# A change to a kernel

A Trainium2 kernel in Tile for eight cores. Each change is traced through the code before it is run; then its result is given, and at the end why.

## The reference

~~~python
import numpy as np
import jax
import jax.numpy as jnp
def _softmax(x, axis=-1):
    return jax.nn.softmax(x, axis=axis)
def _gelu(x):
    return jax.nn.gelu(x, approximate=True)
def _silu(x):
    return jax.nn.silu(x)
def _sigmoid(x):
    return jax.nn.sigmoid(x)
def _layernorm(x, axis=-1, eps=1e-05):
    m = jnp.mean(x, axis=axis, keepdims=True)
    v = jnp.var(x, axis=axis, keepdims=True)
    return (x - m) / jnp.sqrt(v + eps)
def _scatter_add(tgt, idx, src, axis=0):
    return tgt.at[idx].add(src)
def _segment_sum(src, seg, n):
    return jax.ops.segment_sum(src, seg, n)
kernel_name = 'mk_macaron_d1_jaxref_r2_50e679'
def setup_float32(seed: int=0):
    np.random.seed(seed)
    _w = jnp.asarray
    def _L0_attn_setup():
        import jax, jax.numpy as jnp
        import numpy as np
        DIM = 512
        HEADS = 16
        HEAD_DIM = DIM // HEADS
        K = 13
        NS = K // 2
        SCALE = HEAD_DIM ** (-0.5)
        key = jax.random.key(0)
        ks = jax.random.split(key, 5)
        B, L = (2, 2048)
        x = jax.random.normal(ks[0], (B, L, DIM), jnp.float32)
        qkv_w = jax.random.normal(ks[1], (3 * DIM, DIM), jnp.float32) * 0.02
        qkv_b = jnp.zeros((3 * DIM,), jnp.float32)
        rpb = jax.random.normal(ks[2], (HEADS, 2 * K - 1), jnp.float32) * 0.02
        proj_w = jax.random.normal(ks[3], (DIM, DIM), jnp.float32) * 0.02
        proj_b = jnp.zeros((DIM,), jnp.float32)
        return dict(x=x, qkv_w=qkv_w, qkv_b=qkv_b, rpb=rpb, proj_w=proj_w, proj_b=proj_b)
    _L0_attn_in = _L0_attn_setup()
    def _L0_ffn_setup():
        import jax, jax.numpy as jnp
        import numpy as np
        BLOCK_SIZE = 32
        FP6_E2M3_MAX = 7.5
        def _build_fp6_e2m3_grid():
            vals = set()
            for bits in range(64):
                s = bits >> 5 & 1
                e = bits >> 3 & 3
                m = bits & 7
                v = m / 8.0 if e == 0 else (1.0 + m / 8.0) * 2.0 ** (e - 1)
                vals.add(-v if s else v)
            return np.array(sorted(vals), dtype=np.float32)
        _GRID = jnp.asarray(_build_fp6_e2m3_grid())
        def _nearest_on_grid(x, grid):
            idx = jnp.clip(jnp.searchsorted(grid, x), 0, grid.shape[0] - 1)
            idx_lo = jnp.maximum(idx - 1, 0)
            v_hi = grid[idx]
            v_lo = grid[idx_lo]
            return jnp.where(jnp.abs(x - v_lo) <= jnp.abs(x - v_hi), v_lo, v_hi)
        def _mx_quantize(t, eps=1e-30):
            rows, K = t.shape
            blocks = t.reshape(rows, K // BLOCK_SIZE, BLOCK_SIZE)
            scales = jnp.maximum(jnp.max(jnp.abs(blocks), axis=-1) / FP6_E2M3_MAX, eps)
            q = _nearest_on_grid(blocks / scales[..., None], _GRID)
            return (q, scales)
        key = jax.random.key(0)
        k1, k2, k3 = jax.random.split(key, 3)
        x = jax.random.normal(k1, (8, 4096, 512), dtype=jnp.float32)
        weight = jax.random.normal(k2, (512, 512), dtype=jnp.float32) * 0.02
        bias = jax.random.normal(k3, (512,), dtype=jnp.float32) * 0.02
        return {'x': x, 'weight': weight, 'bias': bias}
    _L0_ffn_in = _L0_ffn_setup()
    _d = {'L0_attn_x': _L0_attn_in['x'], 'L0_attn_qkv_w': _L0_attn_in['qkv_w'], 'L0_attn_qkv_b': _L0_attn_in['qkv_b'], 'L0_attn_rpb': _L0_attn_in['rpb'], 'L0_attn_proj_w': _L0_attn_in['proj_w'], 'L0_attn_proj_b': _L0_attn_in['proj_b'], 'L0_ffn_weight': _L0_ffn_in['weight'], 'L0_ffn_bias': _L0_ffn_in['bias']}
    _x0 = _d['L0_attn_x']
    _d['L0_attn_x'] = jax.random.normal(jax.random.fold_in(jax.random.key(0), 1), (4, 4096, 512), dtype=_x0.dtype)
    del _x0
    return _d
def reference_float32(L0_attn_x, L0_attn_qkv_w, L0_attn_qkv_b, L0_attn_rpb, L0_attn_proj_w, L0_attn_proj_b, L0_ffn_weight, L0_ffn_bias):
    def _L0_attn_ref(x, qkv_w, qkv_b, rpb, proj_w, proj_b):
        import jax, jax.numpy as jnp
        import numpy as np
        DIM = 512
        HEADS = 16
        HEAD_DIM = DIM // HEADS
        K = 13
        NS = K // 2
        SCALE = HEAD_DIM ** (-0.5)
        B, L, C = x.shape
        qkv = (x @ qkv_w.T + qkv_b).reshape(B, L, 3, HEADS, HEAD_DIM).transpose(2, 0, 3, 1, 4)
        q, k, v = (qkv[0] * SCALE, qkv[1], qkv[2])
        i = jnp.arange(L)
        ni = jnp.clip(i - NS, 0, L - K)
        pi = NS + jnp.where(i < NS, NS - i, 0) + jnp.where(i + NS >= L, L - i - 1 - NS, 0)
        j = jnp.arange(K)
        nbr = ni[:, None] + j[None, :]
        bidx = pi[:, None] + j[None, :]
        kg = k[:, :, nbr, :]
        vg = v[:, :, nbr, :]
        attn = jnp.einsum('bhld,bhlkd->bhlk', q, kg) + rpb[:, bidx][None]
        attn = jax.nn.softmax(attn, axis=-1)
        out = jnp.einsum('bhlk,bhlkd->bhld', attn, vg)
        out = out.transpose(0, 2, 1, 3).reshape(B, L, C)
        return out @ proj_w.T + proj_b
    def _L0_ffn_ref(x, weight, bias):
        import jax, jax.numpy as jnp
        import numpy as np
        BLOCK_SIZE = 32
        FP6_E2M3_MAX = 7.5
        def _build_fp6_e2m3_grid():
            vals = set()
            for bits in range(64):
                s = bits >> 5 & 1
                e = bits >> 3 & 3
                m = bits & 7
                v = m / 8.0 if e == 0 else (1.0 + m / 8.0) * 2.0 ** (e - 1)
                vals.add(-v if s else v)
            return np.array(sorted(vals), dtype=np.float32)
        _GRID = jnp.asarray(_build_fp6_e2m3_grid())
        def _nearest_on_grid(x, grid):
            idx = jnp.clip(jnp.searchsorted(grid, x), 0, grid.shape[0] - 1)
            idx_lo = jnp.maximum(idx - 1, 0)
            v_hi = grid[idx]
            v_lo = grid[idx_lo]
            return jnp.where(jnp.abs(x - v_lo) <= jnp.abs(x - v_hi), v_lo, v_hi)
        def _mx_quantize(t, eps=1e-30):
            rows, K = t.shape
            blocks = t.reshape(rows, K // BLOCK_SIZE, BLOCK_SIZE)
            scales = jnp.maximum(jnp.max(jnp.abs(blocks), axis=-1) / FP6_E2M3_MAX, eps)
            q = _nearest_on_grid(blocks / scales[..., None], _GRID)
            return (q, scales)
        batch_shape = x.shape[:-1]
        in_features = x.shape[-1]
        x2 = x.astype(jnp.float32).reshape(-1, in_features)
        w2 = weight.astype(jnp.float32)
        xq, xs = _mx_quantize(x2)
        wq, ws = _mx_quantize(w2)
        xd = (xq * xs[..., None]).reshape(x2.shape)
        wd = (wq * ws[..., None]).reshape(w2.shape)
        out = xd @ wd.T + bias
        return out.reshape(*batch_shape, -1)
    x = L0_attn_x
    x = x + 0.5 * _L0_ffn_ref(_layernorm(x, axis=-1), L0_ffn_weight, L0_ffn_bias)
    x = x + _L0_attn_ref(_layernorm(x, axis=-1), L0_attn_qkv_w, L0_attn_qkv_b, L0_attn_rpb, L0_attn_proj_w, L0_attn_proj_b)
    x = x + 0.5 * _L0_ffn_ref(_layernorm(x, axis=-1), L0_ffn_weight, L0_ffn_bias)
    return x
_drawn_inputs = setup_float32
def setup_float32(seed=0):
    import zlib
    import numpy as np
    out = dict(_drawn_inputs(seed))
    spreads = {'L0_attn_qkv_b': (0.0, 0.1), 'L0_attn_proj_b': (0.0, 0.1)}
    factors = {'L0_attn_rpb': 48.072, 'L0_ffn_bias': 3.017}
    for name, (base, spread) in spreads.items():
        noise = np.random.default_rng([zlib.crc32(name.encode()), seed]).standard_normal(out[name].shape)
        drawn = base * np.exp(spread * noise) if base else spread * noise
        out[name] = jnp.asarray(drawn.astype(out[name].dtype))
    for name, factor in factors.items():
        out[name] = (out[name] * factor).astype(out[name].dtype)
    return out
def setup_inputs():
    return {k: jnp.asarray(v).astype(jnp.bfloat16) for k, v in setup_float32(0).items()}
def reference(**inputs):
    out = reference_float32(**{k: v.astype(jnp.float32) for k, v in inputs.items()})
    return jax.tree.map(lambda v: v.astype(jnp.bfloat16), out)
~~~

## The kernel

This version passes the check below.

~~~python
import concourse.bass as bass
from concourse import mybir
from concourse.libnrt import PhysicalAddress, get_dma_mask_from_physical, logical_to_physical_core_id
from concourse.masks import make_identity
A = mybir.AluOpType
F32 = mybir.dt.float32
BF = mybir.dt.bfloat16
I16 = mybir.dt.int16
ET = mybir.EngineType
ACT = mybir.ActivationFunctionType
AX = mybir.AxisListType.X
NTOK = 16384
OWN = 2048
HALO = 6
LOC = OWN + 2 * HALO
QH = 52
QP = 2 * QH
NB = 10
KPAD = 2092
QPAD = NB * 2 * QP
SCALE = 32 ** -0.5
EPS = 1e-5
def input_shard_spec():
    return {}
def kernel(tc, ins, outs):
    nc = tc.nc
    xin = ins["L0_attn_x"].rearrange("b l d -> (b l) d")
    wqkv, bqkv = ins["L0_attn_qkv_w"], ins["L0_attn_qkv_b"]
    rpb, wp, bp = ins["L0_attn_rpb"], ins["L0_attn_proj_w"], ins["L0_attn_proj_b"]
    wf, bf = ins["L0_ffn_weight"], ins["L0_ffn_bias"]
    out = outs[0].rearrange("b l d -> (b l) d")
    pid = nc.partition_id()
    import contextlib
    with contextlib.ExitStack() as es:
        ec = es.enter_context
        const = ec(tc.sbuf_pool(name="const", bufs=1))
        big = ec(tc.sbuf_pool(name="big", bufs=1))
        wk = ec(tc.sbuf_pool(name="wk", bufs=2))
        wa = ec(tc.sbuf_pool(name="wa", bufs=3))
        w4 = ec(tc.sbuf_pool(name="w4", bufs=4))
        sm = ec(tc.sbuf_pool(name="sm", bufs=6))
        cp = ec(tc.sbuf_pool(name="cp", bufs=4))
        xld = ec(tc.sbuf_pool(name="xld", bufs=5))
        pmm = ec(tc.psum_pool(name="pmm", bufs=2))
        ptr = ec(tc.psum_pool(name="ptr", bufs=2))
        psS = ec(tc.psum_pool(name="psS", bufs=2))
        pso = ec(tc.psum_pool(name="pso", bufs=2))
        def perm_view(ap):
            return ap.rearrange("p (b j) -> p j b", b=16)
        def jb(ap):
            return ap.rearrange("p (j b) -> p j b", b=16)
        ec(tc.manual_schedule(engines={ET.Pool}))
        gath = nc.dram_tensor("gath", [8, 8, 128, 1024], BF)
        xnT = big.tile([128, 4, KPAD], BF, name="xnT")
        QT = big.tile([128, 4, QPAD], BF, name="QT")
        KT = big.tile([128, 4, KPAD], BF, name="KT")
        aT = QT
        x1 = big.tile([128, 16, 512], BF, name="x1")
        x1h = big.tile([128, 512], BF, name="x1h")
        nc.gpsimd.memset(xnT[:, :, LOC:KPAD], 0.0)
        nc.gpsimd.memset(QT[:, :, OWN:QPAD], 0.0)
        nc.gpsimd.memset(KT[:, :, LOC:KPAD], 0.0)
        wfn = QT[:, :, 512:1024]
        for rt in range(4):
            nc.sync.dma_start(out=wfn[:, rt, :], in_=wf[:, :].rearrange("(b j) i -> j b i", j=32)[8 * rt:8 * rt + 8])
        xcur = {}
        def load_x(g):
            t = xld.tile([128, 2, 512], BF, name="xs")
            nc.sync.dma_start(out=t[:], in_=xin[bass.ds(pid * OWN + 256 * g, 256), :].rearrange("(p t) d -> p t d", t=2))
            xcur[g] = t
        load_x(0)
        xh = big.tile([12, 512], BF, name="xh")
        nc.sync.dma_start(out=xh[0:6, :], in_=xin[bass.ds((pid + 7) % 8 * OWN + (OWN - 6), 6), :])
        nc.sync.dma_start(out=xh[6:12, :], in_=xin[bass.ds((pid + 1) % 8 * OWN, 6), :])
        load_x(1)
        load_x(2)
        wqn = {}
        def load_wq(c):
            wqn[c] = KT[:, :, 512 * c:512 * c + 512]
            nc.scalar.dma_start(out=wqn[c], in_=wqkv[512 * c:512 * c + 512, :].rearrange("(t p) d -> p t d", p=128))
        load_wq(0)
        bq = const.tile([128, 12], BF, name="bq")
        nc.scalar.dma_start(out=bq[:], in_=bqkv[:].rearrange("(t p) -> p t", p=128))
        brq = const.tile([1, 512], BF, name="brq")
        nc.scalar.dma_start(out=brq[:], in_=bqkv[0:512].unsqueeze(0))
        rp = const.tile([16, 25], BF, name="rp")
        nc.scalar.dma_start(out=rp[:], in_=rpb[:, :])
        brow = const.tile([128, 2, 512], BF, name="brow")
        nc.scalar.dma_start(out=brow[:, 0, :], in_=bf[:].unsqueeze(0).broadcast_to([128, 512]))
        nc.scalar.dma_start(out=brow[:, 1, :], in_=bp[:].unsqueeze(0).broadcast_to([128, 512]))
        load_wq(1)
        load_wq(2)
        wpn = QT[:, :, 0:512]
        for rt in range(4):
            nc.sync.dma_start(out=wpn[:, rt, :], in_=wp[:, :].rearrange("(b j) i -> j b i", j=32)[8 * rt:8 * rt + 8])
        ident = const.tile([128, 128], BF, name="ident")
        make_identity(nc, ident[:])
        mhalf = const.tile([128, 1], F32, name="mhalf")
        nc.vector.memset(mhalf[:], -0.5)
        bqf = const.tile([128, 12], F32, name="bqf")
        nc.vector.tensor_copy(bqf[:], bq[:])
        hb = const.tile([128, 512], BF, name="hb")
        NV = 3
        vbuf = []
        for i in range(NV):
            vb = big.tile([128, 16, 33], BF, name=f"vb{i}")
            nc.gpsimd.memset(vb[:, :, 32:33], 1.0)
            vbuf.append(vb)
        NE = 6
        ebuf = []
        en = [0]
        for i in range(NE):
            eb = big.tile([128, 428], BF, name=f"eb{i}")
            nc.gpsimd.memset(eb[:, 416:428], 1.0)
            ebuf.append(eb)
        tmid = big.tile([128, 4, 4, QH], BF, name="tmid")
        tfull = big.tile([128, 4, 4, 6], BF, name="tfull")
        tfirst = big.tile([128, 4, 4, QH], BF, name="tfirst")
        tlast = big.tile([128, 4, 4, QH], BF, name="tlast")
        def tables():
            N = 128
            scr = [nc.dram_tensor(f"scr{k}", [16, 64, N], BF) for k in range(2)]
            er = const.tile([16, 2, N], BF, name="er")
            nc.gpsimd.memset(er[:], 0.0)
            exr = const.tile([16, 25], BF, name="exr")
            nc.scalar.activation(exr[:], rp[:], ACT.Exp)
            rev = const.tile([16, 25], BF, name="rev")
            for idx in range(25):
                nc.gpsimd.tensor_copy(rev[:, 24 - idx:25 - idx], exr[:, idx:idx + 1])
            nc.gpsimd.tensor_copy(er[:, 0, 0:1], rev[:, 18:19])
            nc.gpsimd.tensor_copy(er[:, 0, N - 12:N], rev[:, 6:18])
            nc.gpsimd.tensor_copy(er[:, 1, 0:7], rev[:, 18:25])
            nc.gpsimd.tensor_copy(er[:, 1, N - 18:N], rev[:, 0:18])
            for k in range(2):
                nc.sync.dma_start(out=scr[k][:, :, :], in_=er[:, k, :].unsqueeze(1).broadcast_to([16, 64, N]))
            def toep(s, i0, n, j):
                flat = s[:, :, :].rearrange("h a n -> h (a n)")
                v = flat[:, 0:64 * (N - 1)].rearrange("h (p m) -> p h m", m=N - 1)
                return v[:, :, i0:i0 + n].rearrange("p (r j) m -> p r j m", j=4)[:, :, j, :]
            for j in range(4):
                for half in range(2):
                    nc.sync.dma_start(out=tmid[64 * half:64 * half + 64, j, :, :], in_=toep(scr[0], 0, QH, j))
                    nc.sync.dma_start(out=tfull[64 * half:64 * half + 64, j, :, :], in_=toep(scr[1], 14 * half, 6, j))
            pm = const.tile([128, 1], F32, name="pm")
            nc.gpsimd.memset(pm[:], 1.0)
            def keep(p0, lo, hi):
                nc.gpsimd.affine_select(out=pm[p0:p0 + 64, :], in_=pm[p0:p0 + 64, :], pattern=[[0, 1]], compare_op=A.is_ge,
                                        fill=0.0, base=-lo, channel_multiplier=1)
                nc.gpsimd.affine_select(out=pm[p0:p0 + 64, :], in_=pm[p0:p0 + 64, :], pattern=[[0, 1]], compare_op=A.is_ge,
                                        fill=0.0, base=hi, channel_multiplier=-1)
            keep(0, 6, 18)
            keep(64, 13, 25)
            return pm
        def tables2(pm):
            var = big.tile([128, 2, 16, 6], BF, name="var")
            nc.vector.tensor_scalar(var[:, 0, :, :], tfull[:].rearrange("p j r i -> p (j r) i"), pm[:, 0:1], None, A.mult)
            for half, i0 in ((0, 0), (1, 14)):
                nc.vector.tensor_copy(var[64 * half:64 * half + 64, 1, :, :],
                                      tmid[64 * half:64 * half + 64].rearrange("p j r i -> p (j r) i")[:, :, i0:i0 + 6])
            sel = big.tile([128, 16, 6], BF, name="sel")
            nc.sync.dma_start(out=sel[0:64, :, :], in_=var[0:64, bass.ds(pid % 2, 1), :, :].rearrange("p o c i -> p (o c) i"))
            nc.sync.dma_start(out=sel[64:128, :, :], in_=var[64:128, bass.ds((pid + 1) % 2, 1), :, :].rearrange("p o c i -> p (o c) i"))
            nc.vector.tensor_copy(tfirst[:], tmid[:])
            nc.vector.tensor_copy(tlast[:], tmid[:])
            nc.vector.tensor_copy(tfirst[0:64].rearrange("p j r i -> p (j r) i")[:, :, 0:6], sel[0:64, :, :])
            nc.vector.tensor_copy(tlast[64:128].rearrange("p j r i -> p (j r) i")[:, :, 14:20], sel[64:128, :, :])
        def quant1(y, P, G):
            am = sm.tile([128, 2, 16], F32, name="am")[0:P, 0:G, :]
            nc.vector.tensor_reduce(am, y[0:P, 0:G, :].rearrange("p g (j b) -> p g b j", b=16), AX, A.max, apply_absolute_value=True)
            yield
            a = sm.tile([128, 2, 16], F32, name="a")[0:P, 0:G, :]
            nc.vector.tensor_scalar(a, am, 1.0 / 7.5, 1e-30, A.mult, A.max)
            rf = sm.tile([128, 2, 16], F32, name="rf")[0:P, 0:G, :]
            nc.vector.reciprocal(rf, a)
            d = sm.tile([128, 2, 16], BF, name="d")[0:P, 0:G, :]
            nc.vector.tensor_copy(d, rf)
            yield
            return am, a, d
        def quant2(st, y, am, a, d, P, G, rstd=None, post=1.0, veng=None):
            veng = veng or nc.gpsimd
            v = (w4 if st else wa).tile([128, 2, 512], BF, name=f"v{st}")
            for g in range(G):
                veng.tensor_tensor(jb(v[0:P, g, :]), jb(y[0:P, g, :]), d[:, g, :].unsqueeze(1).broadcast_to([P, 32, 16]), A.mult)
            sb = sm.tile([128, 2, 16], BF, name="sb")
            sbv = sb[0:P, 0:G, :]
            if rstd is not None:
                s = sm.tile([128, 2, 16], F32, name="s")[0:P, 0:G, :]
                nc.gpsimd.tensor_tensor(s, am, rstd[0:P, 0:G].unsqueeze(2).broadcast_to([P, G, 16]), A.mult)
                nc.gpsimd.tensor_scalar(sbv, s, 1e-30, None, A.max)
            else:
                nc.gpsimd.tensor_scalar(sbv, a, post, None, A.mult)
            yield
            vv = v[0:P, 0:G, :]
            Mv = wk.tile([128, 2, 512], BF, name="M")[0:P, 0:G, :]
            nc.vector.tensor_scalar(Mv.bitcast(I16), vv.bitcast(I16), 0x7f80, 0x40, A.bitwise_and, A.bitwise_or)
            nc.vector.tensor_scalar(Mv, Mv, 1.5, 16.0, A.max, A.mult)
            yield
            nc.vector.tensor_tensor(vv, vv, Mv, A.add)
            nc.vector.tensor_tensor(vv, vv, Mv, A.subtract)
            yield
            for g in range(G):
                nc.vector.tensor_tensor(jb(v[0:P, g, :]), jb(v[0:P, g, :]), sbv[:, g, :].unsqueeze(1).broadcast_to([P, 32, 16]), A.mult)
            yield
            return v
        def run(*gens):
            live = [g for g in gens if g is not None]
            while live:
                for g in list(live):
                    try:
                        next(g)
                    except StopIteration:
                        live.remove(g)
        wfT = const.tile([128, 4, 512], BF, name="wfT")
        wqT = const.tile([128, 4, 1536], BF, name="wqT")
        wpT = const.tile([128, 4, 512], BF, name="wpT")
        def prep_wf(g):
            y = wk.tile([128, 2, 512], BF, name="y1")
            for u in range(2):
                nc.scalar.copy(jb(y[:, u, :]), perm_view(wfn[:, 2 * g + u, :]))
            yield
            q = yield from quant1(y, 128, 2)
            wd = yield from quant2(1, y, *q, 128, 2, None, post=0.5, veng=nc.vector)
            for u in range(2):
                ps = ptr.tile([128, 4, 128], BF, name="tr")
                for k in range(4):
                    nc.tensor.transpose(ps[:, k, :], wd[:, u, 128 * k:128 * k + 128], ident[:])
                nc.scalar.copy(wfT[:, :, 128 * (2 * g + u):128 * (2 * g + u) + 128], ps[:])
                yield
        def prep_wq(c):
            for rt in range(4 * c, 4 * c + 4):
                src = wk.tile([128, 512], BF, name="wpm")
                nc.scalar.copy(jb(src[:]), perm_view(wqn[c][:, rt % 4, :]))
                ps = ptr.tile([128, 4, 128], BF, name="tr")
                for k in range(4):
                    nc.tensor.transpose(ps[:, k, :], src[:, 128 * k:128 * k + 128], ident[:])
                nc.scalar.copy(wqT[:, :, 128 * rt:128 * rt + 128], ps[:])
                yield
        bpe = const.tile([128, 512], BF, name="bpe")
        def prep_wp():
            for rt in range(4):
                ps = ptr.tile([128, 4, 128], BF, name="tr")
                for k in range(4):
                    nc.tensor.transpose(ps[:, k, :], wpn[:, rt, 128 * k:128 * k + 128], ident[:])
                nc.scalar.copy(wpT[:, :, 128 * rt:128 * rt + 128], ps[:])
                yield
            bvb = wk.tile([128, 4, 128], BF, name="bvb")
            nc.gpsimd.tensor_copy(bvb[:], bq[:, 8:12].unsqueeze(2).broadcast_to([128, 4, 128]))
            ps = pmm.tile([128, 512], F32, name="mm")
            for k in range(4):
                nc.tensor.matmul(ps[:], lhsT=bvb[:, k, :], rhs=wpT[:, k, :], start=(k == 0), stop=(k == 3))
            nc.vector.tensor_tensor(jb(bpe[:]), jb(ps[:]), perm_view(brow[:, 1, :]), A.add)
            yield
        def rstd_from(vals, P, G, scale, eps):
            with tc.high_priority(offset=400):
                ve = sm.tile([128, 2], F32, name="ve")
                nc.gpsimd.tensor_scalar(ve[0:P, 0:G], vals, scale, eps, A.mult, A.add)
                rs = sm.tile([128, 2], F32, name="rs")
                nc.gpsimd.tensor_tensor(rs[0:P, 0:G], ve[0:P, 0:G], mhalf[0:P, 0:1].broadcast_to([P, G]), A.pow)
            return rs
        Q2 = 7.5 * 7.5
        def ffn_mm(st, xd, P, G):
            ps = ptr.tile([128, 4, 2, 128], BF, name="tr")
            for g in range(G):
                for k in range(4):
                    nc.tensor.transpose(ps[:, k, g, 0:P], xd[0:P, g, 128 * k:128 * k + 128], ident[0:P, 0:P])
            xT = wk.tile([128, 4, 2, 128], BF, name=f"xT{st}")
            with tc.high_priority(offset=300):
                nc.scalar.copy(xT[:, :, 0:G, 0:P], ps[:, :, 0:G, 0:P])
            yield
            for g in range(G):
                po = pmm.tile([128, 512], F32, name="mm")
                for k in range(4):
                    nc.tensor.matmul(po[0:P, :], lhsT=xT[:, k, g, 0:P], rhs=wfT[:, k, :], start=(k == 0), stop=(k == 3))
                yield g, po
        res = {}
        def A1(g):
            halo = g < 0
            P, G = (12, 1) if halo else (128, 2)
            def src(u):
                return xh[:, :] if halo else xcur[g][:, u, :]
            mv = sm.tile([128, 2, 2], F32, name="mv")
            y = wk.tile([128, 2, 512], BF, name="y0")
            nm = sm.tile([128, 2], F32, name="nm")
            for u in range(G):
                st = sm.tile([128, 6], F32, name="st")
                nc.vector.bn_stats(st[0:P, :], src(u))
                nc.vector.bn_aggr(mv[0:P, u, :], st[0:P, :])
            nc.vector.tensor_scalar(nm[0:P, 0:G], mv[0:P, 0:G, 0], -1.0, None, A.mult)
            yield
            for u in range(G):
                nc.scalar.activation(jb(y[0:P, u, :]), perm_view(src(u)), ACT.Identity, bias=nm[0:P, u:u + 1])
            yield
            q = yield from quant1(y, P, G)
            res["A1", g] = (y, mv, q, src)
        def A1b(g, veng=None):
            P, G = (12, 1) if g < 0 else (128, 2)
            y, mv, q, src = res.pop(("A1", g))
            rs = rstd_from(mv[0:P, 0:G, 1], P, G, Q2, Q2 * EPS)
            xd = yield from quant2(0, y, *q, P, G, rs, veng=veng)
            xb = wk.tile([128, 2, 512], BF, name="xb")
            for u in range(G):
                nc.gpsimd.tensor_tensor(jb(xb[0:P, u, :]), perm_view(src(u)), jb(hb[0:P, :]), A.add)
            res["A", g] = (xd, xb)
            yield
        def A2(g):
            halo = g < 0
            P, G = (12, 1) if halo else (128, 2)
            xd, xb = res.pop(("A", g))
            sums = sm.tile([128, 2], F32, name="sums")
            ssq = sm.tile([128, 2], F32, name="ssq")
            nm2 = sm.tile([128, 2], F32, name="nm2")
            dsts = [x1h[0:P, :]] if halo else [x1[:, 2 * g + u, :] for u in range(G)]
            for it in ffn_mm(0, xd, P, G):
                if it is None:
                    yield
                    continue
                u, po = it
                with tc.high_priority(offset=300):
                    nc.vector.scalar_tensor_tensor(dsts[u], po[0:P, :], 1.0, xb[0:P, u, :], A.mult, A.add, accum_out=sums[0:P, u:u + 1])
                yield
            nc.vector.tensor_scalar(nm2[0:P, 0:G], sums[0:P, 0:G], -1.0 / 512, None, A.mult)
            for u in range(G):
                jk = wk.tile([128, 512], BF, name="jk")
                nc.scalar.activation(jk[0:P, :], dsts[u], ACT.Square, bias=nm2[0:P, u:u + 1], accum_out=ssq[0:P, u:u + 1])
            res["A2", g] = (dsts, nm2, ssq)
            yield
        def A2b(g):
            P, G = (12, 1) if g < 0 else (128, 2)
            dsts, nm2, ssq = res.pop(("A2", g))
            rs2 = rstd_from(ssq[0:P, 0:G], P, G, 1.0 / 512, EPS)
            yield
            xn = wk.tile([128, 2, 512], BF, name="xn")
            for u in range(G):
                with tc.high_priority(offset=300):
                    nc.vector.tensor_scalar(xn[0:P, u, :], dsts[u], nm2[0:P, u:u + 1], rs2[0:P, u:u + 1], A.add, A.mult)
            yield
            res["X", g] = (xn, dsts)
        def A3(g):
            halo = g < 0
            P, G = (12, 1) if halo else (128, 2)
            xn, dsts = res.pop(("X", g))
            ps = ptr.tile([128, 4, 2, 128], BF, name="tr")
            for u in range(G):
                for k in range(4):
                    nc.tensor.transpose(ps[:, k, u, 0:P], xn[0:P, u, 128 * k:128 * k + 128], ident[0:P, 0:P])
            if halo:
                nc.scalar.copy(xnT[:, :, 0:6], ps[:, :, 0, 0:6])
                nc.scalar.copy(xnT[:, :, OWN + 6:OWN + 12], ps[:, :, 0, 6:12])
            else:
                c = 6 + 256 * g
                with tc.high_priority(offset=300):
                    nc.scalar.copy(xnT[:, :, c:c + 256].rearrange("q k (p u) -> q k p u", u=2), ps[:].rearrange("q k u p -> q k p u"))
                for u in range(G):
                    with tc.high_priority(offset=-300):
                        nc.gpsimd.tensor_tensor(dsts[u], dsts[u], bpe[:], A.add)
            yield
        def B(g):
            c0, n = 6 + 256 * g, 256
            for r2 in range(2):
                ps = pmm.tile([128, 2, 256], F32, name="mm")
                for rr in range(2):
                    r = 2 * r2 + rr
                    for k in range(4):
                        nc.tensor.matmul(ps[:, rr, :], lhsT=wqT[:, k, 128 * r:128 * r + 128], rhs=xnT[:, k, c0:c0 + n],
                                         start=(k == 0), stop=(k == 3))
                for rr in range(2):
                    r = 2 * r2 + rr
                    with tc.high_priority(offset=300):
                        nc.scalar.activation(QT[:, r, c0 - 6:c0 - 6 + n], ps[:, rr, :], ACT.Identity, bias=bqf[:, r:r + 1])
                yield
                ps = pmm.tile([128, 2, 256], F32, name="mm")
                for rr in range(2):
                    r = 4 + 2 * r2 + rr
                    for k in range(4):
                        nc.tensor.matmul(ps[:, rr, :], lhsT=wqT[:, k, 128 * r:128 * r + 128], rhs=xnT[:, k, c0:c0 + n],
                                         start=(k == 0), stop=(k == 3))
                with tc.high_priority(offset=300):
                    nc.scalar.copy(KT[:, 2 * r2:2 * r2 + 2, c0:c0 + n], ps[:])
                yield
        def Bhalo():
            ps = pmm.tile([128, 4, 2, 6], F32, name="mm")
            for r in range(4):
                for e, c0 in enumerate((0, OWN + 6)):
                    for k in range(4):
                        nc.tensor.matmul(ps[:, r, e, :], lhsT=wqT[:, k, 512 + 128 * r:512 + 128 * r + 128],
                                         rhs=xnT[:, k, c0:c0 + 6], start=(k == 0), stop=(k == 3))
            for e, c0 in enumerate((0, OWN + 6)):
                nc.scalar.copy(KT[:, :, c0:c0 + 6], ps[:, :, e, :])
            yield
        def C(b):
            Es = []
            vbs = []
            for pr in range(2):
                q0 = QP * (2 * b + pr)
                vb = vbuf[(2 * b + pr) % NV]
                ps = pmm.tile([128, 512], F32, name="mm")
                for k in range(4):
                    for half in range(2):
                        s0 = q0 + QH * half
                        nc.tensor.matmul(ps[64 * half:64 * half + 64, :], lhsT=xnT[:, k, s0:s0 + 64],
                                         rhs=wqT[:, k, 1024:1536], start=(k == 0), stop=(k == 3))
                with tc.high_priority(offset=300):
                    nc.scalar.copy(vb[:, :, 0:32], ps[:].rearrange("p (h d) -> p h d", h=16))
                vbs.append(vb)
                yield
            for jp in range(2):
                sp = [psS.tile([128, 2, 4, QH], F32, name="S") for _ in range(2)]
                for pr in range(2):
                    for r in range(4):
                        for half in range(2):
                            s0 = QP * (2 * b + pr) + QH * half
                            for jj in range(2):
                                j = 2 * jp + jj
                                nc.tensor.matmul(sp[jj][64 * half:64 * half + 64, pr, r, :],
                                                 lhsT=KT[32 * j:32 * j + 32, r, s0:s0 + 64],
                                                 rhs=QT[32 * j:32 * j + 32, r, s0:s0 + QH], start=True, stop=True)
                yield
                for jj in range(2):
                    j = 2 * jp + jj
                    Ef = ebuf[en[0] % NE]
                    en[0] += 1
                    E = Ef[:, 0:416].rearrange("p (a r q) -> p a r q", a=2, r=4)
                    with tc.high_priority(offset=300):
                        nc.scalar.activation(E, sp[jj][:], ACT.Exp, scale=SCALE)
                    if b in (0, NB - 1):
                        for pr in range(2):
                            tab = tfirst if (b == 0 and pr == 0) else (tlast if (b == NB - 1 and pr == 1) else tmid)
                            nc.vector.tensor_tensor(E[:, pr], E[:, pr], tab[:, j], A.mult)
                    else:
                        with tc.high_priority(offset=300):
                            nc.vector.tensor_tensor(E, E, tmid[:, j].unsqueeze(1).broadcast_to([128, 2, 4, QH]), A.mult)
                    Es.append(Ef)
                    yield
            for pr in range(2):
                q0 = QP * (2 * b + pr)
                at = wk.tile([128, 16, 32], BF, name="at")
                for hf in range(2):
                    po = pso.tile([128, 8, 33], F32, name="po")
                    for hh in range(8):
                        h = 8 * hf + hh
                        j, r = h % 4, h // 4
                        for half in range(2):
                            e0 = QH * (4 * pr + r)
                            nc.tensor.matmul(po[64 * half:64 * half + 64, hh, :], lhsT=Es[j][64 * half:64 * half + 64, e0:e0 + 64],
                                             rhs=vbs[pr][64 * half:64 * half + 64, h, :], start=True, stop=True)
                    rc = sm.tile([128, 8], F32, name="rc")
                    with tc.high_priority(offset=300):
                        nc.vector.reciprocal(rc[:], po[:, :, 32])
                    with tc.high_priority(offset=300):
                        nc.vector.tensor_tensor(at[:, 8 * hf:8 * hf + 8, :], po[:, :, 0:32],
                                                rc[:].unsqueeze(2).broadcast_to([128, 8, 32]), A.mult)
                    yield
                ps2 = ptr.tile([128, 4, 128], BF, name="tr")
                for k in range(4):
                    nc.tensor.transpose(ps2[:, k, :], at[:, 4 * k:4 * k + 4, :].rearrange("p h d -> p (h d)"), ident[:])
                for half in range(2):
                    with tc.high_priority(offset=300):
                        nc.scalar.copy(aT[:, :, q0 + QH * half:q0 + QH * half + QH], ps2[:, :, 64 * half:64 * half + QH])
                yield
        def D1(t2):
            G = 2
            sums = sm.tile([128, 2], F32, name="sums")
            ssq = sm.tile([128, 2], F32, name="ssq")
            nm2 = sm.tile([128, 2], F32, name="nm2")
            x2 = w4.tile([128, 2, 512], BF, name="x2")
            y = wk.tile([128, 2, 512], BF, name="y1")
            for g in range(G):
                t = 2 * t2 + g
                ps = pmm.tile([128, 512], F32, name="mm")
                for k in range(4):
                    nc.tensor.matmul(ps[:], lhsT=aT[:, k, 256 * t2 + g:256 * t2 + 256:2], rhs=wpT[:, k, :], start=(k == 0), stop=(k == 3))
                with tc.high_priority(offset=300):
                    nc.vector.scalar_tensor_tensor(x2[:, g, :], ps[:], 1.0, x1[:, t, :], A.mult, A.add, accum_out=sums[:, g:g + 1])
                yield
            nc.vector.tensor_scalar(nm2[:, 0:G], sums[:, 0:G], -1.0 / 512, None, A.mult)
            for g in range(G):
                nc.vector.tensor_scalar(y[:, g, :], x2[:, g, :], nm2[:, g:g + 1], None, A.add)
                jk = wk.tile([128, 512], BF, name="jk")
                nc.scalar.activation(jk[:], x2[:, g, :], ACT.Square, bias=nm2[:, g:g + 1], accum_out=ssq[:, g:g + 1])
            yield
            q = yield from quant1(y, 128, G)
            res["D1", t2] = (y, ssq, q, x2)
        def D1b(t2, veng=None):
            y, ssq, q, x2 = res.pop(("D1", t2))
            rs = rstd_from(ssq[:, 0:2], 128, 2, Q2 / 512, Q2 * EPS)
            xd = yield from quant2(1, y, *q, 128, 2, rs, veng=veng)
            for g in range(2):
                nc.gpsimd.tensor_tensor(x2[:, g, :], x2[:, g, :], hb[:], A.add)
            res["D", t2] = (xd, x2)
            yield
        def D2(t2):
            xd, x2 = res.pop(("D", t2))
            mine = cp.tile([128, 2, 512], BF, name="mine")
            for it in ffn_mm(1, xd, 128, 2):
                if it is None:
                    yield
                    continue
                g, po = it
                with tc.high_priority(offset=300):
                    nc.vector.tensor_tensor(mine[:, g, :].rearrange("p (b j) -> p j b", b=16), jb(po[:]), jb(x2[:, g, :]), A.add)
                yield
            pending[t2] = mine
            yield
        pending = {}
        def send():
            rows = out[:, :].rearrange("(r c p t) d -> r c p (t d)", r=8, c=8, t=2)
            for arm in tc.SwitchCoreId([ET.Pool, ET.SP]):
                rank, base = arm.logical % 8, arm.logical - arm.logical % 8
                pas = [PhysicalAddress.from_phys(logical_to_physical_core_id(base + r, arm.node_id_4), node_id=arm.node_id_4)
                       for r in range(8)]
                masks = [get_dma_mask_from_physical(p.phys, pas[0].phys) for p in pas]
                for c, mine in pending.items():
                    if rank:
                        cc.remote_dma(gath[c, rank], mine[:].rearrange("p t d -> p (t d)"), remote_sem=cc.sems[c],
                                      pid=pas[0].pnc, routing_id=pas[0].rid, dma_engine_mask=masks[rank])
                    else:
                        if c == 0:
                            cc.wait_entry_barrier(synchronizes=[gath[:, :, :, :]])
                        nc.sync.dma_start(out=rows[0, c], in_=mine[:].rearrange("p t d -> p (t d)"))
                        cc.wait_inc(cc.sems[c], sum(m.bit_count() for m in masks[1:]), acquire=[gath[:, :, :, :]])
                        nc.sync.dma_start(out=rows[1:8, c], in_=gath[c, 1:8])
            pending.clear()
        def chain(*gens):
            for g in gens:
                yield from g
        pm = tables()
        run(prep_wf(0), prep_wf(1), A1(0), prep_wq(0))
        nc.gpsimd.tensor_scalar(jb(hb[:]), perm_view(brow[:, 0, :]), 0.5, None, A.mult)
        run(A1b(0, nc.vector), A1(1), prep_wq(1))
        run(A2(0), A1b(1, nc.vector), A1(-1), prep_wq(2))
        run(A2b(0), A1b(-1), A1(2), prep_wp())
        run(A2(-1))
        run(chain(A2b(-1), A3(-1)))
        tables2(pm)
        cc = ec(tc.collective(replica_groups=[list(range(8))], shared_outs=[gath[:, :, :, :]], sems=8))
        bat = {2: [0], 3: [1], 4: [2], 5: [3], 6: [4, 5], 7: [6], 8: [7], 9: [8, 9]}
        for s in range(1, 12):
            if s + 2 < 8:
                load_x(s + 2)
            if s == 2:
                run(Bhalo())
            gens = []
            if 1 <= s <= 8:
                if s > 1:
                    gens.append(chain(A2b(s - 1), A3(s - 1), B(s - 1)))
                else:
                    gens.append(chain(A3(0), B(0)))
            gens += [D2(s - 6)] if 6 <= s <= 11 else []
            gens += [A1b(s + 1)] if s + 1 <= 7 else []
            gens += [D1b(s - 5)] if 5 <= s <= 10 else []
            if s in bat:
                gens.append(chain(*[C(b) for b in bat[s]]))
            if s <= 7:
                gens.append(A2(s))
            if s == 11:
                gens += [D1b(6, nc.vector), D1b(7)]
            gens += [D1(t) for t in ([6, 7] if s == 10 else [s - 4] if 4 <= s <= 9 else [])]
            if s + 2 <= 7:
                gens.append(A1(s + 2))
            run(*gens)
            if pending:
                send()
        for t in (6, 7):
            run(D2(t))
            send()
        def cols(c, u):
            return slice(c + u, c + 256, 2)
        def logits_bounded():
            bd = const.tile([128, 128], BF, name="bd")
            nc.gpsimd.memset(bd[:], 0.0)
            for j in range(4):
                nc.gpsimd.memset(bd[32 * j:32 * j + 32, 32 * j:32 * j + 32], 1.0)
            bl = wk.tile([1, 512], BF, name="jk")
            nc.scalar.activation(bl[:], brq[:], ACT.Copy, scale=0.125)
            def mm4(lhs, rhs):
                ps = pmm.tile([128, 4, 128], F32, name="mm")
                for r in range(4):
                    nc.tensor.matmul(ps[:, r, :], lhsT=lhs[:, r, :], rhs=rhs[:, r, :], start=True, stop=True)
                return ps
            def keep(ps, name):
                t = wk.tile([128, 4, 128], BF, name=name)
                nc.vector.tensor_copy(t[:], ps[:])
                return t
            gr = []
            for o, name in ((0, "xn"), (512, "xb")):
                ps = pmm.tile([128, 4, 128], F32, name="mm")
                for r in range(4):
                    w = slice(o + 128 * r, o + 128 * r + 128)
                    for k in range(4):
                        nc.tensor.matmul(ps[:, r, :], lhsT=wqT[:, k, w], rhs=wqT[:, k, w], start=(k == 0), stop=(k == 3 and o > 0))
                    if o == 0:
                        nc.tensor.matmul(ps[:, r, :], lhsT=bl[:, w], rhs=bl[:, w], start=False, stop=True)
                t = wk.tile([128, 4, 128], BF, name=name)
                nc.vector.tensor_tensor(t[:], ps[:], bd[:].unsqueeze(1).broadcast_to([128, 4, 128]), A.mult)
                gr.append(t)
            gq, gk = gr
            m, mt = keep(mm4(gq, gk), "y0"), keep(mm4(gk, gq), "y1")
            for _ in range(2):
                m, mt = keep(mm4(mt, m), "y0"), keep(mm4(m, mt), "y1")
            col = const.tile([128, 2], F32, name="col")
            nc.vector.memset(col[:], 0.0)
            jk = wk.tile([128, 4, 128], BF, name="xb")
            nc.vector.scalar_tensor_tensor(jk[:], m[:], 1.0, mt[:], A.mult, A.mult, accum_out=col[:, 0:1])
            ra = sm.tile([16, 1], F32, name="ra")
            nc.vector.tensor_reduce(ra[:], rp[:], AX, A.max, apply_absolute_value=True)
            nc.vector.tensor_scalar(col[0:16, 1:2], ra[:], 20.0, None, A.is_le)
            ones = const.tile([128, 1], F32, name="ones")
            nc.vector.memset(ones[:], 1.0)
            ps = pmm.tile([1, 2], F32, name="mm")
            nc.tensor.matmul(ps[:], lhsT=ones[:], rhs=col[:], start=True, stop=True)
            ok = sm.tile([1, 2], F32, name="ok")
            nc.vector.tensor_scalar(ok[:, 0:1], ps[:, 0:1], (50.0 / (576 * SCALE * 1.1)) ** 16, None, A.is_le)
            nc.vector.tensor_scalar(ok[:, 1:2], ps[:, 1:2], 15.5, None, A.is_ge)
            flag = const.tile([1, 1], mybir.dt.int32, name="flag")
            nc.vector.tensor_tensor(flag[:], ok[:, 0:1], ok[:, 1:2], A.mult)
            return flag
        def true_max_path():
            L, NSTEP = 4096, 116
            tab = [x1[:, 4 * t:4 * t + 4, :].rearrange("p a (c k) -> p (a c) k", k=128) for t in range(3)]
            scr = nc.dram_tensor("scrq", [16, 128, 256], BF)
            row = const.tile([16, 256], BF, name="row")
            nc.vector.memset(row[:], 0.0)
            nc.vector.tensor_copy(row[:, 0:13], rp[:, 12:25])
            nc.vector.tensor_copy(row[:, 244:256], rp[:, 0:12])
            nc.sync.dma_start(out=scr[:, :, :], in_=row[:].unsqueeze(1).broadcast_to([16, 128, 256]))
            flat = scr[:, :, :].rearrange("h a n -> h (a n)")[:, 0:128 * 255].rearrange("h (p m) -> p h m", m=255)
            def mask(t, lo, hi, sign):
                v = tab[t][:, :, lo:hi]
                nc.gpsimd.affine_select(out=v, in_=v, pattern=[[0, 16], [sign, hi - lo]], compare_op=A.is_ge,
                                        fill=-1e30, base=6 + sign * lo, channel_multiplier=-sign)
            for t, (lo, hi) in enumerate(((13, 128), (0, 128), (0, 128))):
                nc.sync.dma_start(out=tab[t], in_=flat[:, :, 0:128])
                mask(t, lo, hi, -1)
                mask(t, 0, 115 if t == 2 else 128, 1)
            def windows(b0, b1, ts, rngs):
                t = xld.tile([128, 2, 512], BF, name="xs")
                for u, base in enumerate((b0, b1)):
                    nc.sync.dma_start(out=t[:, u, :], in_=xin[bass.ds(base, 128), :])
                xcur[7] = t
                run(chain(A1(7), A1b(7), A2(7), A2b(7), A3(7), B(7)))
                for u in range(2):
                    kc, qc = cols(6 + 1792, u), cols(1792, u)
                    ps = pmm.tile([128, 512], F32, name="mm")
                    for k in range(4):
                        nc.tensor.matmul(ps[:], lhsT=xnT[:, k, kc], rhs=wqT[:, k, 1024:1536], start=(k == 0), stop=(k == 3))
                    nc.scalar.copy(vbuf[u][:, :, 0:32], ps[:].rearrange("p (h d) -> p h d", h=16))
                    at = wk.tile([128, 16, 32], BF, name="at")
                    for j in range(4):
                        sp = psS.tile([128, 4, 128], F32, name="S")
                        for r in range(4):
                            nc.tensor.matmul(sp[:, r, :], lhsT=QT[32 * j:32 * j + 32, r, qc], rhs=KT[32 * j:32 * j + 32, r, kc],
                                             start=True, stop=True)
                        s = wk.tile([128, 4, 128], F32, name="y0")
                        nc.vector.scalar_tensor_tensor(s[:], sp[:], SCALE, tab[ts[u]][:, j:16:4, :], A.mult, A.add)
                        mx = sm.tile([128, 4], F32, name="mx")
                        nc.vector.tensor_reduce(mx[:], s[:], AX, A.max)
                        nc.vector.tensor_tensor(s[:], s[:], mx[:].unsqueeze(2).broadcast_to([128, 4, 128]), A.subtract)
                        pr = wk.tile([128, 4, 128], BF, name="jk")
                        nc.scalar.activation(pr[:], s[:], ACT.Exp)
                        pT = ptr.tile([128, 4, 128], BF, name="tr")
                        for r in range(4):
                            nc.tensor.transpose(pT[:, r, :], pr[:, r, :], ident[:])
                        pTs = wk.tile([128, 4, 128], BF, name="xn")
                        nc.vector.tensor_copy(pTs[:], pT[:])
                        po = pso.tile([128, 4, 33], F32, name="po")
                        for r in range(4):
                            nc.tensor.matmul(po[:, r, :], lhsT=pTs[:, r, :], rhs=vbuf[u][:, 4 * r + j, :], start=True, stop=True)
                        rc = sm.tile([128, 4], F32, name="rc")
                        nc.vector.reciprocal(rc[:], po[:, :, 32])
                        nc.vector.tensor_tensor(at[:, j:16:4, :], po[:, :, 0:32], rc[:].unsqueeze(2).broadcast_to([128, 4, 32]), A.mult)
                    ps2 = ptr.tile([128, 4, 128], BF, name="tr")
                    for k in range(4):
                        nc.tensor.transpose(ps2[:, k, :], at[:, 4 * k:4 * k + 4, :].rearrange("p h d -> p (h d)"), ident[:])
                    nc.scalar.copy(aT[:, :, qc], ps2[:])
                run(chain(D1(7), D1b(7), D2(7)))
                mine = pending.pop(7)
                for u, base in enumerate((b0, b1)):
                    lo, hi = rngs[u]
                    nc.sync.dma_start(out=out[bass.ds(base + lo, hi - lo), :], in_=mine[lo:hi, u, :])
            with tc.For_i(0, NTOK // L) as b:
                windows(b * L, b * L + (L - 128), (0, 2), ((0, 122), (6, 128)))
                with tc.For_i(0, 17) as i:
                    base = b * L + i * (2 * NSTEP)
                    windows(base + NSTEP, base + 2 * NSTEP, (1, 1), ((6, 122), (6, 122)))
        flag = logits_bounded()
        rv = nc.values_load(flag[0:1, 0:1], min_val=0, max_val=1)
        with tc.If(rv < 1):
            true_max_path()
~~~

## The check

Each version is built for the chip and then run in the instruction-level simulator with its race detector on. The run must end, and the outputs must be finite and agree with the reference within bounds. A version can fail by a data race, a semaphore race, a deadlock, NaN or inf, wrong values, a read of memory that it has not written, or a refusal by the build. The simulator fills memory that was never written with NaN and refuses most reads of bytes that still belong to an earlier tile. Tile gives a tile its slot at its first write; tiles of one tag take their slots in the order in which the code first writes them, while other ready work may be reordered; a deadlock over slots is found when the kernel is built.

## Change 1, to the kernel above

~~~diff
--- before.py
+++ after.py
@@ -533,8 +533,8 @@
         run(chain(A2b(-1), A3(-1)))
         tables2(pm)
         cc = ec(tc.collective(replica_groups=[list(range(8))], shared_outs=[gath[:, :, :, :]], sems=8))
-        bat = {2: [0], 3: [1], 4: [2], 5: [3], 6: [4, 5], 7: [6], 8: [7], 9: [8, 9]}
-        for s in range(1, 12):
+        bat = {2: [0], 3: [1], 4: [2], 5: [3], 6: [4, 5], 7: [6], 8: [7, 8], 9: [9]}
+        for s in range(1, 11):
             if s + 2 < 8:
                 load_x(s + 2)
             if s == 2:
@@ -545,24 +545,22 @@
                     gens.append(chain(A2b(s - 1), A3(s - 1), B(s - 1)))
                 else:
                     gens.append(chain(A3(0), B(0)))
-            gens += [D2(s - 6)] if 6 <= s <= 11 else []
+            if s == 10:
+                gens.append(chain(D1(7), D1b(7, nc.vector), D2(7)))
+                gens.append(chain(D1b(6), D2(6)))
             gens += [A1b(s + 1)] if s + 1 <= 7 else []
-            gens += [D1b(s - 5)] if 5 <= s <= 10 else []
+            gens += [chain(D1b(s - 5), D2(s - 5))] if 5 <= s <= 8 else []
+            gens += [chain(D1b(4), D2(4), D1b(5), D2(5))] if s == 9 else []
             if s in bat:
                 gens.append(chain(*[C(b) for b in bat[s]]))
             if s <= 7:
                 gens.append(A2(s))
-            if s == 11:
-                gens += [D1b(6, nc.vector), D1b(7)]
-            gens += [D1(t) for t in ([6, 7] if s == 10 else [s - 4] if 4 <= s <= 9 else [])]
+            gens += [D1(t) for t in ([4, 5] if s == 8 else [6] if s == 9 else [s - 4] if 4 <= s <= 7 else [])]
             if s + 2 <= 7:
                 gens.append(A1(s + 2))
             run(*gens)
             if pending:
                 send()
-        for t in (6, 7):
-            run(D2(t))
-            send()
         def cols(c, u):
             return slice(c + u, c + 256, 2)
         def logits_bounded():
~~~

### Trace

1. Hunks in order.
 - `bat` moves C(8) from step 9 to step 8, and `range(1, 12)` becomes `range(1, 11)`.
 - Step 10 gets two chains: D1(7), D1b(7, nc.vector), D2(7), and D1b(6), D2(6).
 - D2 no longer runs as its own generator one step behind D1b. It is chained behind D1b: D1b(s-5), D2(s-5) for steps 5 to 8, and 4 then 5 in step 9.
 - The D1 list becomes [4,5] at step 8, [6] at step 9, and s-4 at steps 4 to 7.
 - The tail loop `for t in (6, 7)` with its D2 and `send()` goes.
 - Touched: tags `y1`, `x2`, `v1`, `mine`, `am/a/rf/d`, `ssq`; PSUM tags `tr`, `mm`; `cc.sems[c]`; columns of QT/aT.

2. Are the `res` keys produced before they are popped?
 - D1(0) runs at step 4 and D1b(0) at 5. D1(3) runs at 7 and D1b(3) at 8.
 - D1(4) and D1(5) run at 8, and both D1b at 9. D1(6) runs at 9 and D1b(6) at 10.
 - D1(7) precedes D1b(7) inside its own chain.
 - Each D2 pops ("D", t) after its own D1b in a chain. All eight t appear once, so no KeyError arises.

3. Could the doubled D1 at step 8 block on `y1` (`wk`, 2 slots)?
 - Each y is first written after D1's two matmul segments, so in round 3. It is last read in the first segment of `quant2`, by `veng.tensor_tensor(... y ...)`.
 - Step 8: y(3) is read by D1b(3) in round 1, so y(4) and y(5) of round 3 need only the slots of y(2) and y(3).
 - Step 9: D1b(4) reads y(4) in round 1, and D1(6) writes y(6) in round 3 into that slot. y(5) stays live in the other.
 - Step 10: y(7) takes the slot of y(5), which was read in step 9.
 - Every release precedes the write that needs it in code order, so no cycle forms.

4. The other tags.
 - `x2` has 4 slots: live are 3, 4, 5 at step 8; 4, 5, 6 at step 9; 6, 7 at step 10.
 - `d`, `a` and `ssq` have 6 slots, with at most three D entries waiting; A2(7)'s `ssq` ends at A2b(7) in step 8.
 - `M` has 2 slots and at most two `quant2` in flight: A1b with D1b at steps 5 and 6, D1b(6) with D1b(7) at step 10.
 - `mine` has 4 slots: step 9 makes two and step 10 makes two.
 - `mm` and `tr` tiles are consumed in the segment that fills them; `ffn_mm` yields `g, po` straight to its consumer.
 - No shortage appears.

5. Does `send()` hold with two pending entries, and one step earlier?
 - It loops `for c, mine in pending.items()` and uses `cc.sems[c]`, one semaphore per c, so two chunks do not share a count.
 - c = 0 is now sent after step 5, still alone and first, so `if c == 0: cc.wait_entry_barrier` stays ahead of rank 0's other waits.
 - `load_x(7)` of step 5 is written before that send, so that load does not follow the new sync wait in code order.
 - D2(6) and D2(7) both finish inside step 10, and `if pending: send()` covers them, so removing the tail loses no chunk. The bodies of the collective helpers are not printed.

6. The aT producer for each D1. `aT = QT`. C(b) writes `aT[:, :, q0 + ...]` for queries 208b to 208b+207. D1(t) reads `aT[:, k, 256 * t2 + g:256 * t2 + 256:2]`, columns 256t to 256t+255.
 - D1(0), step 4: 0–255 needs C(0), C(1), done by step 3.
 - D1(3), step 7: 768–1023 needs C(3), C(4) (832–1039), done by step 6.
 - D1(4), step 8: 1024–1279 needs C(4), C(5), C(6) (1248–1455), done by step 7.
 - D1(6), step 9: 1536–1791 needs C(7), C(8), done by step 8.
 - D1(7), step 10: 1792–2047 needs C(8), C(9), done by step 9.
 - D1(5), step 8: 1280–1535 needs C(6) to 1455 and C(7) for 1456–1535. C(7) is in `bat[8]`, the same step. In the old code D1(5) ran at step 9, after C(7).

7. Does the generator order still put C(7) ahead of D1(5)?
 - Step 8's list is: chain(A2b(7), A3(7), B(7)); chain(D1b(3), D2(3)); chain(C(7), C(8)); D1(4); D1(5).
 - `run` gives each one segment per round. D1(5) issues its g=0 matmuls in round 1 and its g=1 matmuls in round 2.
 - C(7) spends rounds 1–2 on V and reaches its logits in round 3. Each `jp` takes one segment for S and two for E, so rounds 3–8.
 - For pr = 0 the two `po` segments are rounds 9 and 10. The copy `nc.scalar.copy(aT[:, :, q0 + QH * half ...])` with q0 = 1456 comes in round 11.
 - So the reads stand about ten rounds before the write in code order.

8. Is that a race or a definite value?
 - Tile derives dependencies from access order as traced. D1(5)'s matmuls therefore depend on the last earlier write of columns 1456–1535, and C(7)'s copies become write-after-read behind them. The order is fixed, so no unordered pair results.
 - The last earlier writer is B(5) at step 6: `nc.scalar.activation(QT[:, r, c0 - 6:c0 - 6 + n], ...)` with c0 - 6 = 1280 and n = 256. These bytes hold Q, written and finite, in the same live `big` tile, so no NaN and no stale-tile refusal follows.

9. Size of the error.
 - Eighty tokens on every core (1456–1535, both parities g) get `wpT` applied to Q instead of to the attention output.
 - Q is a 512-wide product with weights of spread 0.02 on normalised input, so about 0.45 per element; the projection gives about 0.2. The true term is an average of V over a 13-key window, smaller and unrelated.
 - x2 is thus off by roughly 0.2 over whole rows, and the second FFN is fed the wrong rows. That is far above bf16 rounding and covers about 4 % of the output.

10. Does C(7) itself suffer? D1 only reads aT, and C(7)'s logits for those columns read Q unchanged. Its attention for 1456–1535 is computed and written, but D1(5) has already consumed the columns and nothing rereads them in the main path.

11. Weighing. Slots, `res` keys, semaphores and sends close. The one fault is certain on every schedule: D1(5) precedes C(7) in code order, and the derived dependencies preserve that. The run should end with finite outputs that are wrong in 80 tokens per core. The remaining doubt is only how loose the bounds are.

Verdict before the run: it gives wrong values (chance of passing: 4 in 100).

### Result

The version gave wrong values.

~~~text
AssertionError: relative error 4.264724e-02 > 2e-2
assert 0.04264724339567065 < 0.02
~~~

## Trying a fix

Steps 6 to 9 found this fault: D1(5) reads Q in place of C(7)'s output. Eighty of 2048 tokens off by about 0.2 give roughly sqrt(0.039) * 0.2 = 0.04, matching 4.264724e-02 against 2e-2. D1(5) must follow step 8 and precede D1b(5).

~~~diff
--- before.py
+++ after.py
@@ -556,5 +556,5 @@
             if s <= 7:
                 gens.append(A2(s))
-            gens += [D1(t) for t in ([4, 5] if s == 8 else [6] if s == 9 else [s - 4] if 4 <= s <= 7 else [])]
+            gens += [D1(t) for t in ([5, 6] if s == 9 else [s - 4] if 4 <= s <= 8 else [])]
             if s + 2 <= 7:
                 gens.append(A1(s + 2))
~~~

In step 9 all columns up to 1871 of aT are written, so D1(5) and D1(6) read attention output. D1(5) stores its `res` entry in round 6, and D1b(5) pops it in round 10, behind D1b(4) and D2(4). The new risk is `y1`: y(5) takes the slot of y(3), and y(6) that of y(4), read in round 1. `x2` holds 4, 5 and 6 in four slots. No cycle appears, so a pass is very likely. Chance of passing: 93 in 100.

The patched version passed the check.

The run confirms that moving `D1(5)` to step 9 suffices; the patched version was not run on a chip. It cures the fault and gives up step 8's pairing of `D1(4)` with `D1(5)`. The cause's "must follow step 8" is false: the reads need only follow `C(7)`'s copies. With `C(7)` chained behind `C(6)` in step 7, and `C(8)` chained behind `B(7)` in step 8, `D1(5)` could stay in step 8.

## Why change 1 failed

Tile keeps dependencies in traced order, and `aT` is `QT` itself, so a consumer traced ahead of its producer reads the older contents without a race. The rule comes from the code and from Tile's access-order dependencies. The original kernel was protected by having `C(7)` in step 8 and `D1(5)` in step 9. The order is fixed in the program, so a chip would compute the same wrong rows (not run).

The trace in hindsight. The forecast of wrong values was right. Steps 6 and 7 decided it, and step 8 names the right earlier writer, `B(5)`. The pairing of `D1b(6)` with `D1b(7)` in step 4 is loose: by rounds `D1b(7)` enters `quant2` in round 6 of step 10, after `D1b(6)` has left it in round 5, and the bound of two holds all the same. The doubt in step 11, how loose the bounds are, is settled by the run. That run also reached the comparison, so neither a slot deadlock nor a stall in `send` came first. Step 5 left the helper bodies open, and the verdict did not rest on them. The patched version keeps the chains of D1b and D2 and the ten-step loop, still has no tail loop, and passed.

To carry over. When a consumer stage is moved earlier, or a producer later, in a software pipeline of interleaved generators, map its column range to every producer block and check that the last one is traced ahead of it, most simply in an earlier `run`; where the buffer is reused in place, as `aT = QT`, a late producer leaves finite old data and no race report.
